# A change to a kernel

A Trainium2 kernel in raw Bass. Each change is traced through the code before it is run; then its result is given, and at the end why.

## The kernel

This version passes the check below. Parts that the changes do not touch are left out, as marked.

~~~python
from contextlib import ExitStack
import concourse.bass as bass
from concourse import mybir
F32 = mybir.dt.float32
F16 = mybir.dt.float16
I32 = mybir.dt.int32
ALU = mybir.AluOpType
ACT = mybir.ActivationFunctionType
AX = mybir.AxisListType
P = 128
# ... lines 11 to 23 stand in the diff
def build(nc, xT, x, h0T, wx, wh, bias, gateT, w_all, tok0, out):
    B, T, D = x.shape
    H = wh.shape[0]
    E = gateT.shape[2]
    KC = H // P
    TOK = B * T
    STEPS = P // B
    NBLK = T // STEPS
    PAIRS = NBLK // 2
    WIN = 2 * STEPS
    WCOL = w_all.shape[2]
    INNER = WCOL // (3 * KC)
# ... lines 36 to 41 stand in the diff
    RING = 4
    REGION = TOK + P
    ROW = 2 * H
    ROWP = H + PAD
    WINDOW = 2 * E
    FQ = 2 * (NBLK - FIRST)
    LEAST = FQ + 4
    QMAX = FQ + 2 * TOK // P + E - 1
    NQ = QMAX + 2 * WINDOW
# ... lines 51 to 57 stand in the diff
    with ExitStack() as ctx:
        def sb(name, shape, dt):
            return ctx.enter_context(nc.sbuf_tensor(name, shape, dt))
        def ps(name, shape, dt):
            return ctx.enter_context(nc.psum_tensor(name, shape, dt))
        def sem(name):
            return ctx.enter_context(nc.semaphore(name))
        w_hi = sb("w_hi", [P, E, WCOL], F16)
        w_lo = sb("w_lo", [P, E, WCOL], F16)
        w_hi_cols = w_hi[:].rearrange("p e c -> p (e c)")
        w_lo_cols = w_lo[:].rearrange("p e c -> p (e c)")
        ident32 = sb("ident32", [P, P], F32)
        ident16 = sb("ident16", [P, P], F16)
        tri = sb("tri", [P, P], F16)
        all1 = sb("all1", [P, P], F16)
        wx_sb = sb("wx_sb", [P, 2, H], F32)
        wh_hi = sb("wh_hi", [P, 2, H], F16)
        wh_lo = sb("wh_lo", [P, 2, H], F16)
        b_sb = sb("b_sb", [1, H], F32)
        ones = sb("ones", [1, STEPS], F32)
        h0 = sb("h0", [P, 2, B], F32)
        hi = sb("hi", [P, 2, 2, P], F16)
        lo = sb("lo", [P, 2, 2, P], F16)
        xt = sb("xt", [P, 2, 2, P], F32)
        gate_hi = sb("gate_hi", [P, 2, E], F16)
        gate_lo = sb("gate_lo", [P, 2, E], F16)
        rev = sb("rev", [P, E], F32)
        base = sb("base", [P, E], F32)
        seen = sb("seen", [P, 2, E], F16)
# ... lines 87 to 91 left out
        chosen = sb("chosen", [P, E], F16)
        rank = sb("rank", [P, E], F32)
        st = sb("st", [P, 8], F32)
# ... lines 95 to 97 left out
        rows16 = rows[:, :, 0:H].bitcast(F16)
        meta = rows[:, :, H:H + 2]
# ... lines 100 to 103 left out
        cut, at = {}, 0
        for name, n in dict(cmp=P, cnt=E, full=E, new=E, upto=E, step=E, had=E + 1, place=1, floor=1, qi=1, left=1,
                            ej=WINDOW, sj=WINDOW, gj=WINDOW, irow=WINDOW, qrow=NBLK, frow=NBLK, tri8=E * E).items():
            cut[name] = small[0:1, at:at + n]
            at += n
        cmp, cnt, full, new, upto, step_e, had, place, floor, qi, left, ej, sj, gj, irow, qrow, frow, tri8 = cut.values()
        qi, left = qi.bitcast(I32), left.bitcast(I32)
        tri8 = tri8.rearrange("p (a b) -> p a b", a=E)
        xrow = sb("xrow", [P, ROWP], F32)
        xrow16 = xrow[:, 0:H].bitcast(F16)
        xrow_meta = xrow[:, H:H + 2]
        x_T = sb("x_T", [P, 2 * KC, P], F16)
        meta_in = sb("meta_in", [P, 2], F32)
        place_now = sb("place_now", [P, 1], I32)
        weight_now = sb("weight_now", [P, 1], F32)
# ... lines 119 to 126 stand in the diff
        bank = [ps(f"bank{n}", [P, 512], F32) for n in range(8)]
        xw = bank[0:2]
        h32 = bank[2]
        p_y = bank[6]
        misc = bank[7]
        p_x = misc[:, 0:ROW // 2].bitcast(F16)
        p_rows = p_x
# ... lines 134 to 141 stand in the diff
        s_c = sem("consts_vector")
        s_cp = sem("consts_pool")
        s_padc = sem("pad_made")
# ... lines 145 to 158 left out
        s_ch = sem("chunk_hi")
        s_cl = sem("chunk_lo")
# ... lines 161 to 164 left out
        s_xtp = sem("tile_turned")
        s_xt = sem("tile_T")
        s_g = sem("gate_done")
# ... lines 168 to 174 stand in the diff
        s_mt = sem("meta_moved")
        s_y = sem("y_ready")
        s_scat = sem("y_added")
# ... lines 178 to 183 left out
        def is0(v):
            return isinstance(v, int) and v == 0
        def entry(eng, which, q):
            a = queue[0:1, which, q:q + 1] if isinstance(q, int) else queue[0:1, which, bass.ds(q, 1)]
# ... lines 188 to 196 stand in the diff
                        last=blk == NBLK - 1)
        def tiles_last(eng):
            eng.wait_ge(s_up, UP * (NBLK - UP_FROM + 1) + 1)
            return tiles_left(eng)
        @block.sync
        def _(sp):
            sp.dma_start(wh_sb, wh.rearrange("(k p) n -> p k n", p=P)).then_inc(s_w, 16)
            sp.dma_start(wx_sb[:], wx.rearrange("(k p) n -> p k n", p=P)).then_inc(s_w, 16)
            sp.dma_start(b_sb[:], bias).then_inc(s_w, 16)
            sp.dma_start(h0[:], h0T).then_inc(s_w, 16)
            sp.dma_start(gate_sb, gateT).then_inc(s_w, 16)
            sp.dma_start(tok[:], tok0).then_inc(s_w, 16)
            for i in range(2):
                sp.dma_start(xt[:, i], xT[:, :, i * P:(i + 1) * P]).then_inc(s_x[i], 16)
            def load_x(blk, i):
                sp.wait_ge(s_xw, blk + 1)
                sp.dma_start(xt[:, i], xT[:, :, bass.ds((blk + 2) * P, P)]).then_inc(s_x[i], 16)
            def load_tile(q):
                if not is0(q):
                    sp.wait_ge(s_xtp, q)
                    sp.wait_ge(s_mt, 3 * q - 2)
                row = entry(sp, 1, q)
                sp.dma_start(xrow[:], rows_dram[bass.ds(row, P), :]).then_inc(s_xrow, 16)
            def load_tile_a(blk):
                sp.wait_ge(s_up, UP * (blk - UP_FROM + 1))
                sp.wait_ge(s_sc, scattered)
                sp.reg_add(scattered, scattered, 32)
                load_tile(2 * (blk + 1 - FIRST))
            scattered = sp.alloc_register("scattered_count")
            sp.reg_mov(scattered, 32 * (FIRST - 1))
# ... lines 227 to 237 stand in the diff
            for n in range(WINDOW):
# ... lines 239 to 245 stand in the diff
                for i in range(2):
                    load_tile(2 * (pr * 2 + i - FIRST) + 1)
                    load_x(pr * 2 + i, i)
                    load_tile_a(pr * 2 + i)
            for i in range(2):
                load_tile(2 * (NBLK - 2 + i - FIRST) + 1)
                load_tile_a(NBLK - 2 + i)
            load_tile(FQ + 1)
            sp.wait_ge(s_up, UP * (NBLK - UP_FROM) + 2)
            for e in range(E):
                n = sp.value_load(counts_i[0:1, e:e + 1], min_val=0, max_val=TOK)
                sp.dma_start(rows_dram[bass.ds(n + e * REGION, P), :], pad[:]).then_inc(s_fill, 16)
            sp.wait_ge(s_fill, 16 * E)
            sp.wait_ge(s_sc, 32 * NBLK)
            sp.wait_ge(s_up, UP * (NBLK - UP_FROM + 1) + 1)
            m = tiles_left(sp)
            with sp.Fori(FQ + 2, m + LEAST) as q:
                load_tile(q)
            sp.wait_ge(s_scat_last, 16)
            sp.dma_start(out.rearrange("b t d -> (b t) d"), acc[0:TOK, :]).then_inc(s_out, 16)
            sp.wait_ge(s_out, 16)
        @block.tensor
        def _(pe):
            def xw_mm(i, p, q, start=False):
                m, k = q // 3, q % 3
                dst = xw[p][:, i * P:(i + 1) * P].rearrange("p (t c b) -> p t c b", c=2, b=B)[:, :, m, :]
                flags = dict(start=start, stop=False, skip_group_check=True)
                if k == 0:
                    return pe.matmul(dst, b_sb[0:1, m * P:(m + 1) * P], ones[0:1, :], **flags)
                mv = xt[:, i, k - 1, :].rearrange("p (t a b) -> p t a b", a=2, b=B)[:, :, p, :]
                return pe.matmul(dst, wx_sb[:, k - 1, m * P:(m + 1) * P], mv, **flags)
            def next_xw(blk, i, tt):
                for p in range(2):
                    if tt in XW_AT[p]:
                        q = XW_AT[p].index(tt)
                        if tt == min(XW_AT[0] + XW_AT[1]):
                            pe.wait_ge(s_x[1 - i], 16 * ((blk + 1) // 2 + 1) if isinstance(blk, int) else
                                       (blk - i) * 8 + 16 * (1 + i))
                        mm = xw_mm(1 - i, p, q)
                        if tt == max(XW_AT[0] + XW_AT[1]):
                            mm.then_inc(s_xw, 1)
            def route(i, gi, tt):
                if tt == 1:
                    n = 0
                    for k in range(2):
                        for hp, gp in ((hi, gate_hi), (hi, gate_lo), (lo, gate_hi)):
                            mm = pe.matmul(p_lg, hp[:, i, k, :], gp[:, k, :], start=(n == 0), stop=(n == 5))
                            n += 1
                    mm.then_inc(s_lg, 1)
                if tt in (4, 6):
                    pe.wait_ge(s_rt, gi * RT + 1)
                    src = hi if tt == 4 else lo
                    for k in range(2):
                        c = (0 if tt == 4 else H) + k * P
                        mm = pe.transpose(p_rows[:, c:c + P], src[:, i, k, :], ident16[:])
                    mm.then_inc(s_tr, 1)
                if tt == 14:
                    pe.wait_ge(s_rows, gi * 4 + 4)
                    pe.wait_ge(s_rt, gi * RT + 13)
                    pe.matmul(p_rank, tri[:], chosen[:], start=True, stop=False)
                    pe.matmul(p_rank, all1[:], seen[:, i, :], start=False, stop=True)
                    pe.matmul(p_cnt, all1[:], seen[:, 1 - i, :], start=False, stop=True,
                              skip_group_check=True).then_inc(s_rk, 1)
            def turn_x(q):
                pe.wait_ge(s_xrow, 16 * (q + 1))
# ... lines 311 to 361 stand in the diff
                pi, pt = (i, tt - 1) if tt else (1 - i, STEPS - 1)
                if tt in (2, 3):
                    pe.wait_ge(s_clr, 2 * blk + tt - 1)
                pe.wait_ge(s_hi, n + 1)
                for w in (wh_hi, wh_lo):
                    for m in range(2):
                        for k in range(2):
                            pe.matmul(preact(i, tt)[:, B * m:B * m + B], w[:, k, m * P:(m + 1) * P],
                                      hi[:, pi, k, B * pt:B * pt + B], start=False, stop=False, skip_group_check=True)
                pe.wait_ge(s_lo, n + 1)
                for m in range(2):
                    for k in range(2):
                        mm = pe.matmul(preact(i, tt)[:, B * m:B * m + B], wh_hi[:, k, m * P:(m + 1) * P],
                                       lo[:, pi, k, B * pt:B * pt + B], start=False, stop=False, skip_group_check=True)
                mm.then_inc(s_pre, 1)
                if not last:
# ... lines 378 to 388 stand in the diff
                if ahead and tt == TURN_X_AT[0]:
# ... lines 390 to 395 stand in the diff
                        step(pr * 2 + i, i, tt, **modes(pr, i))
            pe.wait_ge(s_prep, 6)
            pe.wait_ge(s_c, 3)
            pe.wait_ge(s_cp, 5)
            pe.wait_ge(s_x[0], 16)
            for p in range(2):
                for q in range(6):
                    mm = xw_mm(0, p, q, start=(q == 0))
            mm.then_inc(s_xw, 1)
            pair(0)
            pair(1)
# ... lines 407 to 453 stand in the diff
                    cols = slice((n % 2) * H, (n % 2 + 1) * H)
                    act.copy(rows16[:, n // 2, cols], p_rows[:, cols]).then_inc(s_rows, 1)
# ... lines 456 to 489 stand in the diff
                src = preact(i, tt).rearrange("p (c b) -> p c b", c=2)
                act.activation(hi[:, i, :, B * tt:B * tt + B], src, ACT.Tanh, scale=1 / SCALE).then_inc(s_hi, 1)
                act.activation(h32[:, 4 * (tt % 2):4 * (tt % 2) + 4], preact(i, tt), ACT.Tanh,
                               scale=1 / SCALE).then_inc(s_h32, 1)
# ... lines 494 to 509 stand in the diff
                        step(pr * 2 + i, i, tt, **modes(pr, i))
            act.wait_ge(s_w, 96)
            act.activation(st[:, 7:8], h0[:, 0, 0:1], ACT.Silu).then_inc(s_sil, 1)
            act.copy(hi[:, 1, :, P - B:P], h0[:]).then_inc(s_hi, 1)
            pair(0)
            pair(1)
# ... lines 516 to 548 stand in the diff
            def route(i, gi, tt):
                def done(k):
                    v.wait_ge(s_rt, gi * RT + k)
# ... lines 552 to 556 left out
                if tt == 3:
                    done(1)
                    op(v.tensor_reduce(st[:, 0:1], lg[:], AX.X, ALU.max))
                if tt == 4:
                    done(2)
                    op(v.scalar_tensor_tensor(out=pick[:], in0=lg[:], scalar=st[:, 0:1], in1=rev[:],
                                              op0=ALU.is_equal, op1=ALU.mult))
                if tt == 5:
                    done(3)
                    op(v.tensor_reduce(st[:, 4:5], pick[:], AX.X, ALU.max))
                if tt == 6:
                    done(4)
                    op(v.tensor_scalar(oh1[:], rev[:], st[:, 4:5], None, ALU.is_equal))
                if tt == 7:
                    done(5)
                    op(v.scalar_tensor_tensor(out=lg2[:], in0=oh1[:], scalar=NEG, in1=lg[:],
                                              op0=ALU.mult, op1=ALU.add))
                if tt == 8:
                    done(6)
                    op(v.tensor_reduce(st[:, 1:2], lg2[:], AX.X, ALU.max))
                if tt == 9:
                    done(7)
                    op(v.scalar_tensor_tensor(out=pick[:], in0=lg2[:], scalar=st[:, 1:2], in1=rev[:],
                                              op0=ALU.is_equal, op1=ALU.mult))
                if tt == 10:
                    done(8)
                    op(v.tensor_reduce(st[:, 4:5], pick[:], AX.X, ALU.max))
                    op(v.tensor_tensor(st[:, 5:6], st[:, 0:1], st[:, 1:2], ALU.subtract))
                if tt == 11:
                    done(10)
                    op(v.tensor_scalar(oh2[:], rev[:], st[:, 4:5], None, ALU.is_equal))
# ... lines 588 to 597 left out
                if tt == 16:
                    done(14)
                    op(v.tensor_tensor_reduce(pick[:], oh1[:], rank[:], 1.0, 0.0, ALU.mult, ALU.add, st[:, 2:3]))
                if tt == 17:
                    done(15)
                    op(v.tensor_tensor_reduce(pick[:], oh2[:], rank[:], 1.0, 0.0, ALU.mult, ALU.add, st[:, 3:4]))
# ... lines 604 to 606 left out
                    op(v.tensor_scalar(meta[:, 0, 1:2], st[:, 6:7], 0.5 / SCALE, 0.5 / SCALE, ALU.mult, ALU.add))
                if tt == 18:
                    op(v.tensor_scalar(meta[:, 1, 1:2], st[:, 6:7], -0.5 / SCALE, 0.5 / SCALE, ALU.mult, ALU.add))
                    op(v.tensor_copy(meta[:, :, 0:1], tok[:].unsqueeze(1).to_broadcast([P, 2, 1])))
                if tt == 19:
                    done(19)
                    op(v.tensor_scalar(tok[:], tok[:], float(STEPS), None, ALU.add))
                    v.wait_ge(s_rows, gi * 4 + 4)
                    op(v.tensor_copy(slot[:], st[:, 2:4]))
            def update(n, k, flush=False):
                if k == 15:
                    regs["at"] = v.value_load(qi, min_val=0, max_val=QMAX)
# ... lines 619 to 621 left out
                q3 = cmp[:, 0:E * NBLK].rearrange("p (e q) -> p e q", e=E)
# ... lines 623 to 627 left out
                elif k == 1:
                    o = v.tensor_tensor(q3, cnt.unsqueeze(2).to_broadcast([1, E, NBLK]),
                                        (frow if flush else qrow).unsqueeze(1).to_broadcast([1, E, NBLK]), ALU.is_ge)
                elif k == 2:
                    o = v.tensor_reduce(full, q3, AX.X, ALU.add)
                elif k == 3:
                    o = v.tensor_tensor(new, full, had[:, 0:E], ALU.subtract)
                elif k == 4:
                    o = v.tensor_tensor(e3, tri8, new.unsqueeze(1).to_broadcast([1, E, E]), ALU.mult)
                elif k == 5:
                    o = v.tensor_reduce(upto, e3, AX.X, ALU.add)
                elif k == 6:
                    o = v.tensor_tensor(j3, irow.unsqueeze(2).to_broadcast([1, WINDOW, E]), each(upto), ALU.is_ge)
                elif k == 7:
                    o = v.tensor_reduce(ej, j3, AX.X, ALU.add)
                elif k == 8:
                    o = v.tensor_tensor(step_e, had[:, 1:E + 1], had[:, 0:E], ALU.subtract)
                elif k == 9:
                    o = v.tensor_tensor(step_e, step_e, new, ALU.subtract)
                elif k == 10:
                    o = v.tensor_tensor(j3, j3, each(step_e), ALU.mult)
                elif k == 11:
                    o = v.tensor_reduce(sj, j3, AX.X, ALU.add)
                elif k == 12:
                    o = v.tensor_tensor(sj, sj, irow, ALU.add)
                elif k == 13:
                    o = v.tensor_scalar(sj, sj, had[:, 0:1], float(P), ALU.add, ALU.mult)
                elif k == 14:
                    o = v.scalar_tensor_tensor(out=gj, in0=ej, scalar=float(REGION), in1=sj,
                                               op0=ALU.mult, op1=ALU.add)
                elif k == 15:
                    o = v.tensor_scalar(queue[0:1, 0, bass.ds(regs["at"], WINDOW)], ej, float(E - 1), None, ALU.min)
                elif k == 16:
                    o = v.tensor_copy(queue[0:1, 1, bass.ds(regs["at"], WINDOW)], gj)
                elif k == 17:
                    o = v.tensor_copy(had[:, 0:E], full)
                elif k == 18:
                    o = v.tensor_scalar(floor, floor, 2.0, None, ALU.add)
                elif k == 19:
                    o = v.scalar_tensor_tensor(out=place, in0=upto[:, E - 1:E], scalar=place, in1=floor,
                                               op0=ALU.add, op1=ALU.max)
                elif k == 20:
                    o = v.tensor_copy(qi, place)
                else:
# ... lines 672 to 688 stand in the diff
                    v.wait_ge(s_mt, 3 * q)
                v.tensor_copy(meta_in[:], xrow_meta).then_inc(s_mt, 1)
            def shift(q):
                v.wait_ge(s_mt, 3 * q + 1)
                if not is0(q):
                    v.wait_ge(s_scat, 16 * q)
                v.tensor_copy(place_now[:], meta_in[:, 0:1]).then_inc(s_mt, 1)
# ... lines 696 to 710 stand in the diff
                v.wait_ge(s_h32, n + 1)
                v.tensor_tensor(lo[:, i, :, B * tt:B * tt + B],
                                h32[:, 4 * (tt % 2):4 * (tt % 2) + 4].rearrange("p (c b) -> p c b", c=2),
                                hi[:, i, :, B * tt:B * tt + B], ALU.subtract).then_inc(s_lo, 1)
                if tt < 2:
                    v.memset(xw[tt % 2][:, (1 - i) * P:(2 - i) * P], 0.0).then_inc(s_clr, 1)
                if routes:
                    route(1 - i, blk - 1, tt)
                    if not isinstance(blk, int) or blk >= UP_FROM:
                        if tt == 16:
                            update(blk - UP_FROM, 0)
# ... lines 722 to 742 stand in the diff
                        step(pr * 2 + i, i, tt, **modes(pr, i))
            v.memset(ones[:], 1.0).then_inc(s_c, 1)
            v.memset(all1[:], 1.0).then_inc(s_c, 1)
            v.memset(seen[:], 0.0).then_inc(s_c, 1)
# ... lines 747 to 753 stand in the diff
            v.tensor_scalar(gate_hi[:], gate_sb, SCALE, None, ALU.mult).then_inc(s_prep, 1)
            v.tensor_scalar(wx_sb[:], wx_sb[:], SCALE, None, ALU.mult).then_inc(s_prep, 1)
            v.tensor_scalar(b_sb[:], b_sb[:], SCALE, None, ALU.mult).then_inc(s_prep, 1)
            v.wait_ge(s_prep, 4)
            v.scalar_tensor_tensor(out=wh_lo[:], in0=wh_sb, scalar=SCALE, in1=wh_hi[:],
                                   op0=ALU.mult, op1=ALU.subtract).then_inc(s_prep, 1)
            v.scalar_tensor_tensor(out=gate_lo[:], in0=gate_sb, scalar=SCALE, in1=gate_hi[:],
                                   op0=ALU.mult, op1=ALU.subtract).then_inc(s_prep, 1)
            v.wait_ge(s_hi, 1)
            v.tensor_tensor(lo[:, 1, :, P - B:P], h0[:], hi[:, 1, :, P - B:P], ALU.subtract).then_inc(s_lo, 1)
            v.wait_ge(s_cp, 5)
            v.wait_ge(s_padc, 3)
            v.wait_ge(s_hid, 1)
            pair(0)
            pair(1)
# ... lines 769 to 808 stand in the diff
                return pool.iota(out, pattern, base=base_, channel_multiplier=mult,
                                 allow_small_or_imprecise_dtypes=True)
            pool.memset(ident32[:], 0.0).then_inc(s_cp, 1)
# ... lines 812 to 815 left out
            pool.affine_select(out=ident32[:], in_=ident32[:], compare_op=ALU.not_equal, fill=1.0, base=0,
# ... lines 817 to 822 left out
            pool.tensor_copy(ident16[:], ident32[:]).then_inc(s_cp, 1)
# ... lines 824 to 827 left out
            iota(qrow, [[P, NBLK]], P)
            iota(frow, [[P, NBLK]], 1)
            iota(pad[:, H:H + 1], [[0, 1]], TOK, 1).then_inc(s_padc, 1)
# ... lines 831 to 834 left out
            def scatter_rows():
                pool.wait_ge(s_cp, 5)
                pool.wait_ge(s_rt, routed)
                for k in range(2):
                    pool.indirect_dma_start(rows_dram, bass.IndirectOffsetOnAxis(ap=slot[:, k:k + 1], axis=0),
                                            rows[:, k, :], None).then_inc(s_sc, 16)
                pool.reg_add(routed, routed, RT)
            def add_results(s=s_scat):
                pool.wait_ge(s_acc, 16 * (2 + WINDOW))
                pool.wait_ge(s_y, ready)
                pool.indirect_dma_start(acc, bass.IndirectOffsetOnAxis(ap=place_now[:, 0:1], axis=0),
                                        y_sb[:], None, compute_op=ALU.add).then_inc(s, 16)
                pool.reg_add(ready, ready, 1)
            for _ in range(FIRST - 1):
                scatter_rows()
            with pool.Fori(FIRST, NBLK):
# ... lines 851 to 856 left out
            m = tiles_last(pool)
            with pool.Fori(FQ + 2, m + LEAST - 1):
# ... lines 859 to 892 left out
~~~

## The check

Each version is built for the chip and then run in the instruction-level simulator with its race detector on. The run must end, and the outputs must be finite and agree with the reference within bounds. A version can fail by a data race, a semaphore race, a deadlock, NaN or inf, wrong values, a read of memory that it has not written, or a refusal by the build. The simulator fills memory that was never written with NaN and refuses most reads of bytes that still belong to an earlier tile. The race detector takes semaphore waits and drains, with what follows from them, as order. Queue order serves between TensorE's matmuls and transposes, except in the row-tile case below; on another engine it does not order a compute instruction's write after an earlier compute instruction's read, whatever the distance. It also counts as data races, when nothing orders them, two engines on one PSUM bank and 32-partition quadrant, reads included; two matmuls from different row tiles of one tiling mode into one bank and quadrant; and two Pool instructions in which different Q7 cores both read or both write the same 16 partitions, the cores being counted from each operand's start partition. A wait on an engine's compute instruction covers its earlier compute instructions. Most reads of SBUF or PSUM bytes last written under another tensor's name are refused, padding included.

## Change 1, to the kernel above

~~~diff
--- before.py
+++ after.py
@@ -11,13 +11,16 @@
 SCALE = 16.0
 NEG = -3.0e38
 PAD = 8
-G_AT, U_AT = (8, 14), (11, 17)
-SILU_AT, MUL_AT = (11, 17), (14, 20)
-TURN_AT, HI_AT, LO_AT = (20, 23), (21, 24), (22, 25)
-DOWN_AT, Y_AT = 26, 32
-TILE_B = 24
-TURN_X_AT, X_OUT_AT = (57, 21), (58, 22)
-TAKE_AT, SHIFT_AT = (58, 24), (63, 48)
+ROWS_AT = (8, 9, 10, 11)
+TILE_AT = (2, 34)
+G_AT, U_AT = (0, 8), (4, 12)
+SILU_AT, MUL_AT = (4, 5, 12, 13), (8, 9, 16, 17)
+HI_AT, LO_AT = (10, 11, 18, 19), (11, 12, 19, 20)
+DOWN_AT = (16, 17, 18, 19, 22, 23, 24, 25)
+SHIFT_AT, Y_AT = 22, 27
+TURN_X_AT, X_OUT_AT = (61, 29), (62, 30)
+TAKE_AT = (61, 29)
+BURST_AT = range(22, 28)
 XW_AT = ((3, 5, 7, 25, 45, 49), (4, 22, 24, 46, 48, 56))
 UPDATE_AT = (26, 27, 28, 29, 30, 31, 32, 33, 34, 35, 36, 37, 39, 40, 41, 42, 43, 45, 47, 50, 51, 52)
 FIRST = 4
@@ -36,6 +39,7 @@
     HALF = INNER // 2
     IC = INNER // P
     HC = IC // 2
+    QC = IC // 4 * P
     GU = KC * 2 * INNER
     CHUNK = 512
     NCH = E * WCOL // CHUNK
@@ -51,7 +55,7 @@
     RT = 21
     UP = len(UPDATE_AT)
     UP_FROM = 2
-    assert KC == 2 and B == 2 and HALF == 512 and NCH <= STEPS + 36 and FIRST % 2 == 0
+    assert KC == 2 and B == 2 and HALF == 512 and 2 * NCH <= 3 * STEPS and FIRST % 2 == 0
     rows_dram = nc.dram_tensor("expert_rows", (E * REGION + WINDOW * P, ROWP), F32, kind="Internal").ap()
     acc = nc.dram_tensor("accumulated", (TOK + P, H), F32, kind="Internal").ap()
     w_cols = w_all.rearrange("p e c -> p (e c)")
@@ -119,8 +123,8 @@
         y_sb = sb("y_sb", [P, H], F32)
         arena = sb("arena", [P, 2 * INNER], F32)
         hid = arena[:, 0:INNER]
-        hT_hi = arena[:, INNER:INNER + INNER // 2].bitcast(F16).rearrange("p (c t) -> p c t", c=IC)
-        hT_lo = arena[:, INNER + INNER // 2:2 * INNER].bitcast(F16).rearrange("p (c t) -> p c t", c=IC)
+        hT_hi = arena[:, INNER:INNER + INNER // 2].bitcast(F16)
+        hT_lo = arena[:, INNER + INNER // 2:2 * INNER].bitcast(F16)
         stage = arena[:].rearrange("p (a c) -> p a c", a=RING)
         wh_sb = stage[:, 0, :].rearrange("p (k n) -> p k n", k=2)
         gate_sb = stage[:, 1, 0:2 * E].rearrange("p (k e) -> p k e", k=2)
@@ -134,8 +138,9 @@
         p_lg = misc[:, 0:E]
         p_rank = misc[:, 256:256 + E]
         p_cnt = misc[:, 320:320 + E]
-        BETWEEN = dict(g=(bank[3], bank[3]), u=(bank[4], bank[4]), h=(bank[5], bank[5]))
-        AFTER = dict(g=(bank[3], bank[0]), u=(bank[4], bank[1]), h=(bank[5], bank[2]))
+        BETWEEN = dict(g=(bank[3], bank[3]), u=(bank[4], bank[4]))
+        AFTER = dict(g=(bank[3], bank[0]), u=(bank[4], bank[1]))
+        spare = bank[5]
         s_w = sem("weights_in")
         s_x = [sem("x_in0"), sem("x_in1")]
         s_st = [sem(f"stage_in{n}") for n in range(RING)]
@@ -168,7 +173,6 @@
         s_u = sem("up_done")
         s_sil = sem("silu_done")
         s_hid = sem("hidden_done")
-        s_th = sem("hidden_turned")
         s_hhi = sem("hT_hi_done")
         s_hlo = sem("hT_lo_done")
         s_d = sem("down_done")
@@ -188,9 +192,11 @@
             return eng.value_load(a, min_val=0, max_val=(E - 1, E * REGION + (WINDOW - 1) * P)[which])
         def tiles_left(eng):
             return eng.value_load(left, min_val=0, max_val=QMAX - LEAST)
-        def chunk_of(t):
-            n = t if t < STEPS else (t - 28 if t >= STEPS + 28 else None)
-            return n if n is not None and n < NCH else None
+        def split_of(blk, tt):
+            n = blk * STEPS + tt - 4 if isinstance(blk, int) else -1
+            return n if 0 <= n < 2 * NCH else None
+        def half_stage(n):
+            return stage[:, n // 2 % RING, (n % 2) * CHUNK // 2:(n % 2 + 1) * CHUNK // 2]
         def modes(pr, i):
             blk = pr * 2 + i if isinstance(pr, int) else None
             return dict(routes=blk != 0, tiles=blk is None or blk >= FIRST, ahead=blk is None or blk >= FIRST - 1,
@@ -227,11 +233,10 @@
             sp.wait_ge(s_prep, 6)
             for c in range(NCH):
                 if c >= RING:
-                    sp.wait_ge(s_cl, c - RING + 1)
+                    sp.wait_ge(s_cl, 2 * (c - RING + 1))
                 sp.dma_start(stage[:, c % RING], w_cols[:, c * CHUNK:(c + 1) * CHUNK]).then_inc(s_st[c % RING], 16)
-                if c == STEPS:
-                    load_x(0, 0)
-            load_x(1, 1)
+                if c in (16, 48, 80):
+                    load_x((c - 16) // 32, (c - 16) // 32 % 2)
             sp.dma_start(acc[0:TOK, :], x.rearrange("b t d -> (b t) d")).then_inc(s_acc, 16)
             sp.wait_ge(s_padc, 3)
             sp.dma_start(acc[TOK:TOK + P, :], pad[:, 0:H]).then_inc(s_acc, 16)
@@ -239,7 +244,6 @@
                 a = E * REGION + n * P
                 sp.dma_start(rows_dram[a:a + P, :], pad[:]).then_inc(s_acc, 16)
             sp.wait_ge(s_acc, 16 * (2 + WINDOW))
-            load_x(2, 0)
             load_x(3, 1)
             load_tile_a(3)
             with sp.Fori(FIRST // 2, PAIRS - 1) as pr:
@@ -311,51 +315,51 @@
                 for c in range(2 * KC):
                     mm = pe.transpose(p_x[:, c * P:(c + 1) * P], xrow16[:, c * P:(c + 1) * P], ident16[:])
                 mm.then_inc(s_xtp, 1)
-            def gate_up(e, up, h, banks, n0, n1):
-                prods = [(xpart, w, k) for k in range(KC) for xpart, w in ((k, w_hi), (KC + k, w_hi), (k, w_lo))]
-                dst = banks["u" if up else "g"][h]
-                for n in range(n0, n1):
-                    xpart, w, k = prods[n]
-                    a = k * 2 * INNER + up * INNER + h * HALF
-                    rhs = w[:, bass.ds(e, 1), a:a + HALF].rearrange("p a c -> p (a c)")
-                    mm = pe.matmul(dst[:], x_T[:, xpart, :], rhs, start=(n == 0), stop=(n == 3 * KC - 1),
-                                   skip_group_check=True)
-                if n1 == 3 * KC:
+            def gate_up(e, up, c, banks):
+                h, a = c // HC, up * INNER + c * P
+                dst = banks["u" if up else "g"][h][:, (c % HC) * P:(c % HC + 1) * P]
+                n = 0
+                for k in range(KC):
+                    for w, xpart in ((w_hi, k), (w_hi, KC + k), (w_lo, k)):
+                        lhs = w[:, bass.ds(e, 1), k * 2 * INNER + a:k * 2 * INNER + a + P]
+                        mm = pe.matmul(dst, lhs.rearrange("p a c -> p (a c)"), x_T[:, xpart, :],
+                                       start=(n == 0), stop=(n == 3 * KC - 1), skip_group_check=True)
+                        n += 1
+                if c % HC == HC - 1:
                     mm.then_inc(s_u if up else s_g, 1)
-            def turn_hidden(q, h, banks):
-                pe.wait_ge(s_hid, 2 * q + h + 2)
-                if h and banks is BETWEEN:
-                    pe.wait_ge(s_hlo, 2 * q + 1)
-                for c in range(HC):
-                    a = h * HALF + c * P
-                    mm = pe.transpose(banks["h"][h][:, c * P:(c + 1) * P], hid[:, a:a + P], ident32[:])
-                mm.then_inc(s_th, 1)
-            def down(e, q, n0, n1):
-                if n0 == 0:
-                    pe.wait_ge(s_hlo, 2 * q + 2)
-                parts = ((hT_hi, w_hi), (hT_hi, w_lo), (hT_lo, w_hi))
-                for n in range(n0, n1):
-                    c, (hp, w) = n // 3, parts[n % 3]
+            def down(e, q, c):
+                if c % HC == 0:
+                    pe.wait_ge(s_hlo, 4 * q + 6 + 2 * (c // HC))
+                for n, (hp, w) in enumerate(((hT_hi, w_hi), (hT_hi, w_lo), (hT_lo, w_hi))):
                     rhs = w[:, bass.ds(e, 1), GU + c * H:GU + (c + 1) * H].rearrange("p a c -> p (a c)")
-                    mm = pe.matmul(p_y[:, 0:H], hp[:, c, :], rhs, start=(n == 0), stop=(n == 3 * IC - 1))
-                if n1 == 3 * IC:
+                    mm = pe.matmul(p_y[:, 0:H], hp[:, c * P:(c + 1) * P], rhs, start=(c == 0 and n == 0),
+                                   stop=(c == IC - 1 and n == 2))
+                if c == IC - 1:
                     mm.then_inc(s_d, 1)
+            def keep_warm(n):
+                while n > 0:
+                    pe.matmul(spare[:, 0:min(n, 4) * P], wh_hi[:, 0, 0:P], w_hi_cols[:, 0:min(n, 4) * P],
+                              start=True, stop=True, skip_group_check=True)
+                    n -= 4
             experts = {}
             def tile(blk, a, tt):
                 q = 2 * (blk - FIRST) + a
-                for h in range(2):
-                    for up, at in ((0, G_AT[h]), (1, U_AT[h])):
-                        if at <= tt < at + 3:
-                            if tt == at:
-                                if h == 0 and not up:
-                                    pe.wait_ge(s_xt, q + 1)
-                                    experts[a] = entry(pe, 0, q)
-                                pe.wait_ge(s_hid if up else s_sil, 2 * q + h + 1)
-                            gate_up(experts[a], up, h, BETWEEN, 2 * (tt - at), 2 * (tt - at) + 2)
-                    if tt == TURN_AT[h]:
-                        turn_hidden(q, h, BETWEEN)
-                if DOWN_AT <= tt < DOWN_AT + 6:
-                    down(experts[a], q, 4 * (tt - DOWN_AT), 4 * (tt - DOWN_AT) + 4)
+                busy = False
+                for up in range(2):
+                    at = (G_AT, U_AT)[up]
+                    for h in range(2):
+                        if tt == at[h]:
+                            if h == 0 and not up:
+                                pe.wait_ge(s_xt, 2 * q + 2)
+                                experts[a] = entry(pe, 0, q)
+                            pe.wait_ge(s_hid if up else s_sil, 4 * q + 2 * h + 1)
+                        if at[h] <= tt < at[h] + HC:
+                            gate_up(experts[a], up, HC * h + tt - at[h], BETWEEN)
+                            busy = True
+                if tt in DOWN_AT:
+                    down(experts[a], q, DOWN_AT.index(tt))
+                    busy = True
+                return busy
             def step(blk, i, tt, routes, tiles, ahead, last):
                 t = i * STEPS + tt
                 n = blk * STEPS + tt
@@ -378,11 +382,15 @@
                     next_xw(blk, i, tt)
                 if routes:
                     if tt == 1 and tiles:
-                        pe.wait_ge(s_xt, 2 * (blk - FIRST) + 1)
+                        pe.wait_ge(s_xt, 4 * (blk - FIRST) + 2)
                     route(1 - i, blk - 1, tt)
                 if tiles:
-                    tile(blk, 0, tt)
-                    tile(blk, 1, tt - TILE_B)
+                    a = tile(blk, 0, tt - TILE_AT[0])
+                    b = tile(blk, 1, tt - TILE_AT[1])
+                    if tt in BURST_AT:
+                        keep_warm(5 if a or b else 9)
+                    elif not (a or b) and tt != 1:
+                        keep_warm(6)
                     if tt == TURN_X_AT[1]:
                         pe.wait_ge(s_up, UP * (blk - UP_FROM) + 1)
                         turn_x(2 * (blk - FIRST) + 1)
@@ -390,6 +398,8 @@
                     if not tiles:
                         pe.wait_ge(s_up, UP * (blk - UP_FROM) + 1)
                     turn_x(2 * (blk + 1 - FIRST))
+                if ahead and not tiles and tt >= STEPS - 8:
+                    keep_warm(9)
             def pair(pr):
                 for i in range(2):
                     for tt in range(STEPS):
@@ -407,47 +417,47 @@
             with pe.Fori(FIRST // 2, PAIRS - 1) as pr:
                 pair(pr)
             pair(PAIRS - 1)
-            def all_gate_up(q):
+            def all_gate_up(q, halves=(0, 1)):
+                if 0 in halves:
+                    experts[0] = entry(pe, 0, q)
+                    pe.wait_ge(s_xt, 2 * q + 2)
+                    pe.wait_ge(s_hid, 4 * q + 1)
+                for h in halves:
+                    for up in range(2):
+                        for c in range(HC):
+                            gate_up(experts[0], up, h * HC + c, AFTER)
+            def all_down(q, turn=None):
                 e = entry(pe, 0, q)
-                pe.wait_ge(s_xt, q + 1)
-                pe.wait_ge(s_hid, 2 * q + 1)
-                for h in range(2):
-                    for up in range(2):
-                        gate_up(e, up, h, AFTER, 0, 3 * KC)
-            def all_down(q):
-                down(entry(pe, 0, q), q, 0, 3 * IC)
-            def all_turn(q):
-                for h in range(2):
-                    turn_hidden(q, h, AFTER)
+                for c in range(IC):
+                    if c == HC and turn is not None:
+                        turn_x(turn)
+                    down(e, q, c)
             pe.wait_ge(s_hi, T + 1)
             pe.wait_ge(s_lo, T + 1)
-            pe.wait_ge(s_xt, FQ + 1)
-            for tt in (1, 4, 6):
-                route(1, NBLK - 1, tt)
-            all_gate_up(FQ)
+            pe.wait_ge(s_xt, 2 * FQ + 2)
+            route(1, NBLK - 1, 1)
+            all_gate_up(FQ, (0,))
+            route(1, NBLK - 1, 4)
+            route(1, NBLK - 1, 6)
+            all_gate_up(FQ, (1,))
             route(1, NBLK - 1, 14)
-            all_turn(FQ)
             pe.wait_ge(s_up, UP * (NBLK - UP_FROM) + 1)
             turn_x(FQ + 1)
             all_down(FQ)
             all_gate_up(FQ + 1)
             m = tiles_last(pe)
             turn_x(FQ + 2)
-            all_turn(FQ + 1)
             with pe.Fori(FQ + 2, m + LEAST - 1) as q:
                 all_gate_up(q)
-                turn_x(q + 1)
-                all_down(q - 1)
-                all_turn(q)
+                all_down(q - 1, q + 1)
             all_gate_up(m + LEAST - 1)
             all_down(m + LEAST - 2)
-            all_turn(m + LEAST - 1)
             all_down(m + LEAST - 1)
         @block.scalar
         def _(act):
             def route(gi, tt):
-                if 7 <= tt < 11:
-                    n = tt - 7
+                if tt in ROWS_AT:
+                    n = ROWS_AT.index(tt)
                     act.wait_ge(s_tr, gi * 2 + 2)
                     if n == 0 and not is0(gi):
                         act.wait_ge(s_sc, gi * 32)
@@ -456,34 +466,36 @@
                 if tt == 12:
                     act.wait_ge(s_rt, gi * RT + 10)
                     act.activation(st[:, 6:7], st[:, 5:6], ACT.Tanh, scale=0.5 / SCALE).then_inc(s_tanh, 1)
-            def x_out(q):
-                act.wait_ge(s_xtp, q + 1)
-                act.copy(x_T[:].rearrange("p c t -> p (c t)"), p_x[:, 0:ROW]).then_inc(s_xt, 1)
-            def silu(q, h, banks):
-                act.wait_ge(s_g, 2 * q + 1 + h)
-                act.activation(hid[:, h * HALF:(h + 1) * HALF], banks["g"][h][:], ACT.Silu,
-                               scale=1 / SCALE).then_inc(s_sil, 1)
-            def hidden_hi(q, h, banks):
-                act.wait_ge(s_th, 2 * q + 1 + h)
-                act.copy(hT_hi[:, h * HC:(h + 1) * HC, :].rearrange("p c t -> p (c t)"),
-                         banks["h"][h][:]).then_inc(s_hhi, 1)
+            def x_out(q, parts=(0, 1)):
+                for n in parts:
+                    act.wait_ge(s_xtp, q + 1)
+                    act.copy(x_T[:, KC * n:KC * (n + 1), :].rearrange("p c t -> p (c t)"),
+                             p_x[:, KC * n * P:KC * (n + 1) * P]).then_inc(s_xt, 1)
+            def silu(q, j, banks):
+                if j % 2 == 0:
+                    act.wait_ge(s_g, 2 * q + 1 + j // 2)
+                act.wait_ge(s_hlo, 4 * q + j + 1)
+                act.activation(hid[:, j * QC:(j + 1) * QC], banks["g"][j // 2][:, (j % 2) * QC:(j % 2 + 1) * QC],
+                               ACT.Silu, scale=1 / SCALE).then_inc(s_sil, 1)
+            def hidden_hi(q, j):
+                act.wait_ge(s_hid, 4 * q + j + 2)
+                act.copy(hT_hi[:, j * QC:(j + 1) * QC], hid[:, j * QC:(j + 1) * QC]).then_inc(s_hhi, 1)
             def weigh(q):
                 act.wait_ge(s_d, q + 1)
                 act.wait_ge(s_mt, 3 * q + 3)
                 act.activation(y_sb[:], p_y[:, 0:H], ACT.Copy, scale=weight_now[:, 0:1]).then_inc(s_y, 1)
             def tile(blk, a, tt):
                 q = 2 * (blk - FIRST) + a
-                for h in range(2):
-                    if tt == SILU_AT[h]:
-                        silu(q, h, BETWEEN)
-                    if tt == HI_AT[h]:
-                        hidden_hi(q, h, BETWEEN)
+                if tt in SILU_AT:
+                    silu(q, SILU_AT.index(tt), BETWEEN)
+                if tt in HI_AT:
+                    hidden_hi(q, HI_AT.index(tt))
                 if tt == Y_AT:
                     weigh(q)
-            def split(c):
+            def split(n):
+                c, cols = n // 2, slice(n * CHUNK // 2, (n + 1) * CHUNK // 2)
                 act.wait_ge(s_st[c % RING], 16 * (c // RING + 1))
-                act.activation(w_hi_cols[:, c * CHUNK:(c + 1) * CHUNK], stage[:, c % RING], ACT.Copy,
-                               scale=SCALE).then_inc(s_ch, 1)
+                act.activation(w_hi_cols[:, cols], half_stage(n), ACT.Copy, scale=SCALE).then_inc(s_ch, 1)
             def step(blk, i, tt, routes, tiles, ahead, last):
                 n = blk * STEPS + tt
                 act.wait_ge(s_pre, n + 1)
@@ -494,16 +506,14 @@
                 if routes:
                     route(blk - 1, tt)
                 if tiles:
-                    tile(blk, 0, tt)
-                    tile(blk, 1, tt - TILE_B)
-                    if tt == X_OUT_AT[1]:
-                        x_out(2 * (blk - FIRST) + 1)
-                if ahead and tt == X_OUT_AT[0]:
-                    x_out(2 * (blk + 1 - FIRST))
-                if isinstance(blk, int) and blk < 2:
-                    c = chunk_of(n)
-                    if c is not None:
-                        split(c)
+                    tile(blk, 0, tt - TILE_AT[0])
+                    tile(blk, 1, tt - TILE_AT[1])
+                    if 0 <= tt - X_OUT_AT[1] < 2:
+                        x_out(2 * (blk - FIRST) + 1, (tt - X_OUT_AT[1],))
+                if ahead and 0 <= tt - X_OUT_AT[0] < 2:
+                    x_out(2 * (blk + 1 - FIRST), (tt - X_OUT_AT[0],))
+                if split_of(blk, tt) is not None:
+                    split(split_of(blk, tt))
             def pair(pr):
                 for i in range(2):
                     for tt in range(STEPS):
@@ -516,33 +526,31 @@
             with act.Fori(FIRST // 2, PAIRS - 1) as pr:
                 pair(pr)
             pair(PAIRS - 1)
-            for tt in range(7, 11):
+            def all_silu(q):
+                for j in range(4):
+                    silu(q, j, AFTER)
+            def all_hi(q):
+                for j in range(4):
+                    hidden_hi(q, j)
+            for tt in ROWS_AT:
                 route(NBLK - 1, tt)
             route(NBLK - 1, 12)
-            for h in range(2):
-                silu(FQ, h, AFTER)
-            for h in range(2):
-                hidden_hi(FQ, h, AFTER)
+            all_silu(FQ)
+            all_hi(FQ)
             x_out(FQ + 1)
             weigh(FQ)
-            for h in range(2):
-                silu(FQ + 1, h, AFTER)
+            all_silu(FQ + 1)
             m = tiles_last(act)
             x_out(FQ + 2)
-            for h in range(2):
-                hidden_hi(FQ + 1, h, AFTER)
+            all_hi(FQ + 1)
             with act.Fori(FQ + 2, m + LEAST - 1) as q:
-                silu(q, 0, AFTER)
-                silu(q, 1, AFTER)
+                all_silu(q)
                 x_out(q + 1)
                 weigh(q - 1)
-                hidden_hi(q, 0, AFTER)
-                hidden_hi(q, 1, AFTER)
-            silu(m + LEAST - 1, 0, AFTER)
-            silu(m + LEAST - 1, 1, AFTER)
+                all_hi(q)
+            all_silu(m + LEAST - 1)
             weigh(m + LEAST - 2)
-            hidden_hi(m + LEAST - 1, 0, AFTER)
-            hidden_hi(m + LEAST - 1, 1, AFTER)
+            all_hi(m + LEAST - 1)
             weigh(m + LEAST - 1)
         @block.vector
         def _(v):
@@ -672,17 +680,16 @@
                     o = v.tensor_scalar(left, place, -float(LEAST), 0.0, ALU.add, ALU.max)
                 o.then_inc(s_up, 1)
             regs = {}
-            def times_up(q, h, banks):
-                v.wait_ge(s_sil, 2 * q + 2 + h)
-                v.wait_ge(s_u, 2 * q + 1 + h)
-                part = hid[:, h * HALF:(h + 1) * HALF]
-                v.scalar_tensor_tensor(out=part, in0=banks["u"][h][:], scalar=1 / SCALE, in1=part,
-                                       op0=ALU.mult, op1=ALU.mult).then_inc(s_hid, 1)
-            def hidden_lo(q, h, banks):
-                v.wait_ge(s_hhi, 2 * q + 1 + h)
-                cs = slice(h * HC, (h + 1) * HC)
-                v.tensor_tensor(hT_lo[:, cs, :].rearrange("p c t -> p (c t)"), banks["h"][h][:],
-                                hT_hi[:, cs, :].rearrange("p c t -> p (c t)"), ALU.subtract).then_inc(s_hlo, 1)
+            def times_up(q, j, banks):
+                v.wait_ge(s_sil, 4 * q + 2 + j)
+                v.wait_ge(s_u, 2 * q + 1 + j // 2)
+                part = hid[:, j * QC:(j + 1) * QC]
+                v.scalar_tensor_tensor(out=part, in0=banks["u"][j // 2][:, (j % 2) * QC:(j % 2 + 1) * QC],
+                                       scalar=1 / SCALE, in1=part, op0=ALU.mult, op1=ALU.mult).then_inc(s_hid, 1)
+            def hidden_lo(q, j):
+                v.wait_ge(s_hhi, 4 * q + j + 1)
+                cols = slice(j * QC, (j + 1) * QC)
+                v.tensor_tensor(hT_lo[:, cols], hid[:, cols], hT_hi[:, cols], ALU.subtract).then_inc(s_hlo, 1)
             def take(q):
                 v.wait_ge(s_xrow, 16 * (q + 1))
                 if not is0(q):
@@ -696,15 +703,16 @@
                 v.tensor_copy(weight_now[:], meta_in[:, 1:2]).then_inc(s_mt, 1)
             def tile(blk, a, tt):
                 q = 2 * (blk - FIRST) + a
-                for h in range(2):
-                    if tt == MUL_AT[h]:
-                        times_up(q, h, BETWEEN)
-                    if tt == LO_AT[h]:
-                        hidden_lo(q, h, BETWEEN)
-            def split(c):
-                v.wait_ge(s_ch, c + 1)
-                cols = slice(c * CHUNK, (c + 1) * CHUNK)
-                v.scalar_tensor_tensor(out=w_lo_cols[:, cols], in0=stage[:, c % RING], scalar=SCALE,
+                if tt in MUL_AT:
+                    times_up(q, MUL_AT.index(tt), BETWEEN)
+                if tt in LO_AT:
+                    hidden_lo(q, LO_AT.index(tt))
+                if tt == SHIFT_AT:
+                    shift(q)
+            def split(n):
+                v.wait_ge(s_ch, n + 1)
+                cols = slice(n * CHUNK // 2, (n + 1) * CHUNK // 2)
+                v.scalar_tensor_tensor(out=w_lo_cols[:, cols], in0=half_stage(n), scalar=SCALE,
                                        in1=w_hi_cols[:, cols], op0=ALU.mult, op1=ALU.subtract).then_inc(s_cl, 1)
             def step(blk, i, tt, routes, tiles, ahead, last):
                 n = blk * STEPS + tt
@@ -722,21 +730,14 @@
                         if tt in UPDATE_AT[1:]:
                             update(blk - UP_FROM, UPDATE_AT.index(tt))
                 if tiles:
-                    tile(blk, 0, tt)
-                    tile(blk, 1, tt - TILE_B)
+                    tile(blk, 0, tt - TILE_AT[0])
+                    tile(blk, 1, tt - TILE_AT[1])
                     if tt == TAKE_AT[1]:
                         take(2 * (blk - FIRST) + 1)
-                    if tt == SHIFT_AT[1]:
-                        shift(2 * (blk - FIRST) + 1)
-                if ahead:
-                    if tt == TAKE_AT[0]:
-                        take(2 * (blk + 1 - FIRST))
-                    if tt == SHIFT_AT[0]:
-                        shift(2 * (blk + 1 - FIRST))
-                if isinstance(blk, int) and blk < 2:
-                    c = chunk_of(n)
-                    if c is not None:
-                        split(c)
+                if ahead and tt == TAKE_AT[0]:
+                    take(2 * (blk + 1 - FIRST))
+                if split_of(blk, tt) is not None:
+                    split(split_of(blk, tt))
             def pair(pr):
                 for i in range(2):
                     for tt in range(STEPS):
@@ -747,7 +748,7 @@
             v.memset(rows[:, :, H:], 0.0)
             v.memset(had, 0.0)
             v.memset(place, 0.0)
-            v.memset(qi.bitcast(F32), 0.0)
+            v.memset(qi.bitcast(F32), 0.0).then_inc(s_hlo, 4)
             v.memset(floor, -2.0).then_inc(s_hid, 1)
             v.wait_ge(s_w, 96)
             v.tensor_scalar(wh_hi[:], wh_sb, SCALE, None, ALU.mult).then_inc(s_prep, 1)
@@ -769,40 +770,39 @@
             with v.Fori(FIRST // 2, PAIRS - 1) as pr:
                 pair(pr)
             pair(PAIRS - 1)
+            def all_times_up(q):
+                for j in range(4):
+                    times_up(q, j, AFTER)
+            def all_lo(q):
+                for j in range(4):
+                    hidden_lo(q, j)
             for tt in range(2, 14):
                 route(1, NBLK - 1, tt)
-            for h in range(2):
-                times_up(FQ, h, AFTER)
+            all_times_up(FQ)
             for tt in range(15, 20):
                 route(1, NBLK - 1, tt)
             last = NBLK - UP_FROM
             update(last, 0)
             v.wait_ge(s_up, UP * last + 1)
             v.tensor_copy(counts_i[:], cnt).then_inc(s_up, 1)
+            all_lo(FQ)
+            shift(FQ)
             take(FQ + 1)
-            for h in range(2):
-                hidden_lo(FQ, h, AFTER)
             for k in range(1, UP):
                 update(last, k, flush=True)
+            all_times_up(FQ + 1)
+            m = tiles_last(v)
+            all_lo(FQ + 1)
             shift(FQ + 1)
-            for h in range(2):
-                times_up(FQ + 1, h, AFTER)
-            m = tiles_last(v)
             take(FQ + 2)
-            for h in range(2):
-                hidden_lo(FQ + 1, h, AFTER)
             with v.Fori(FQ + 2, m + LEAST - 1) as q:
-                times_up(q, 0, AFTER)
-                times_up(q, 1, AFTER)
+                all_times_up(q)
+                all_lo(q)
                 shift(q)
                 take(q + 1)
-                hidden_lo(q, 0, AFTER)
-                hidden_lo(q, 1, AFTER)
-            times_up(m + LEAST - 1, 0, AFTER)
-            times_up(m + LEAST - 1, 1, AFTER)
+            all_times_up(m + LEAST - 1)
+            all_lo(m + LEAST - 1)
             shift(m + LEAST - 1)
-            hidden_lo(m + LEAST - 1, 0, AFTER)
-            hidden_lo(m + LEAST - 1, 1, AFTER)
         @block.gpsimd
         def _(pool):
             def iota(out, pattern, base_, mult=0):
~~~

### Trace

1. The diff, in order.
- Constants: new slot tables; `TILE_AT=(2,34)`; `BURST_AT`.
- `QC`, and the assert `2*NCH <= 3*STEPS`.
- `hT_hi`/`hT_lo` become flat views of `arena`; bank 5 becomes `spare`; `s_th` goes.
- `split_of`/`half_stage`: weight splits in half chunks.
- sync: `s_cl` count doubled, `load_x` moved into the chunk loop.
- tensor: `gate_up` swaps operands and writes transposed chunks; `turn_hidden` goes; `keep_warm` is new; tail reordered.
- scalar: `x_out` in two parts, `silu`/`hidden_hi` in quarters.
- vector: `times_up`/`hidden_lo` in quarters, `shift` moved, `s_hlo` seeded with 4.

2. Geometry. HALF=512 gives INNER=1024, IC=8, HC=4, QC=256. H=256, STEPS=64, GU=4096, WCOL=6144. With E=8 NCH is 96, so `2 * NCH <= 3 * STEPS` reads 192<=192. Splits run from step 4 to step 195, which is block 3, tt 3, inside the unrolled pairs. Tiles begin in block 4, so all weights are split by then.

3. Is the swapped product still right? Stationary is `w[:, e, k*2*INNER + up*INNER + c*P ...+P]`, moving is `x_T[:, xpart, :]`. The output is inner index on partitions by tokens. The pairs hi·hi, hi·lo and lo·hi remain. `down` takes `hp[:, c*P:(c+1)*P]` as stationary and rows `GU + c*H`, giving tokens by H. The hidden transpose is no longer needed. Each chunk's `start` clears the bank's bits, but a chunk ends before the next starts, and finished data stays. A chunk's six fp16 products add into one slice of 128 float32 columns, and the HC=4 slices of a half fit one bank.

4. Seeds and counts for q.
- `s_hid` and `s_sil` start at 1, `s_hlo` at 4, `s_hhi` at 0.
- `silu` j waits `s_hlo` 4q+j+1: quarter j of tile q-1 has been subtracted, so `hid` is free. At q=0, j=3 needs 4, the seed.
- `times_up` waits `s_sil` 4q+2+j and `s_u` 2q+1+j//2.
- `hidden_hi` waits `s_hid` 4q+j+2; `hidden_lo` waits `s_hhi` 4q+j+1.
- `down` waits 4q+6 at c=0 and 4q+8 at c=4, two and four quarters.
All agree. An increment of 4 on a compute instruction is unusual; the Trainium skill's overview says compute semaphores go by 1, but whether the builder refuses 4 is not shown.

5. Banks 3 and 4 inside blocks. PE gate half 1 at offset 8 waits `s_sil` 4q+3: silu j0 and j1 (offsets 4, 5) finished reading bank 3. Up half 1 at 12 waits `s_hid` 4q+3: times_up j0, j1 at 8, 9. The next tile's gate waits 4(q+1)+1. No overlap of engines on a bank. Offsets are also feasible: gate 0–3, silu 4, up 4–7, mul 8, hi 10, lo 11–12, down 16.

6. Does `hidden_hi(q)` overwrite `hT_hi` while `down(q-1)` reads it? In blocks the chain s_hid ← s_u(q) follows `down(q-1)` on PE (tile 1's down ends at tt 59, tile 0's at 27). In the tail `all_gate_up(q)` precedes `all_down(q-1)`, so s_u does not cover it. There scalar runs `weigh(q-1)`, waiting `s_d` q, before `all_hi(q)`. For FQ+1, `weigh(FQ)` stands earlier; for the last tile, `weigh(m + LEAST - 2)`. `hT_lo` follows through `s_hhi`. Covered.

7. `p_y`: `all_down(q-1)` restarts bank 6 after `s_hlo` of q-1, which needs `all_hi(q-1)`, queued after `weigh(q-2)`. The final down follows `weigh(L-1)` the same way.

8. Bank 7 and `x_T`. `turn_x` at 29 and 61, `x_out` parts at 30/31 and 62/63, each raising `s_xt`, so 2 per tile. Waits are 2q+2 and `4 * (blk - FIRST) + 2`, the same number. At 29 the `s_up` wait covers the rank and count reads. `x_T` is overwritten at 30, after PE's gate/up reads ended at tt 17; tile 1's end at 49, before 62. In the tail `turn_x(q+1)` follows `all_gate_up(q)`, which waited for both parts of `x_out(q)`.

9. `shift` and `take`. Tile 0: shift tt 24, take of tile 1 at 29, shift 56, take next at 61. `take` waits `s_mt` 3q, the previous shift's total. `shift(q)` waits `s_scat` 16q, so `y_sb`, `place_now` and `weight_now` are free; `weigh` at 29 and 61 waits 3q+3. The unprinted pool loop issues the adds, and the earlier code already needed each add sooner than the moved shifts do.

10. Tail cycle check, loop trip q. `turn_x(q+1)` in mid-down needs row q+1; sync needs `s_xtp` q+1 and `s_mt` 3q+1, both from the previous trip. Scalar `x_out(q+1)` needs that turn; `weigh(q-1)` needs the down and `shift(q-1)`, the previous trip; then `all_hi(q)` lets vector run `all_lo(q)`. For FQ: `all_gate_up(FQ,(1,))` precedes route 14, which feeds vector's route 15 after `all_times_up(FQ)`. `all_lo(FQ+1)` needs `turn_x(FQ+2)`, whose load needs all updates, queued earlier on vector. No cycle. Minimum trips: m=0 gives one, q=FQ+2.

11. Sync. Chunk c waits both halves of c-4: `2*(c-RING+1)`. `load_x(0,0)` at c=16 falls near step 30; `load_x(1,1)` at c=48 near step 94, needing `s_xw` 2 from step 56, used at 131; `load_x(2,0)` at c=80 near 158, used at 195. `load_x(3,1)` needs `s_xw` 4 at step 184, used at 259. No stall loop.

12. `keep_warm` reads `wh_hi` and the first 512 columns of `w_hi`, written by scalar at steps 4 and 5; its first call is block 3, tt 56, behind `s_hi` waits. It writes bank 5, which no engine reads. At most 512 columns per matmul.

13. `silu` first writes `hid` over the stage bytes in block 4; it waits `s_g`, and PE had waited `s_lo` past vector's last split. Same tensor `arena`, so no name fault.

14. Tail banks 0 and 1: `s_hi` and `s_lo` at T+1 cover the last preact readers, `s_lo` through `s_h32`.

15. Forecast: no fault found. The riskiest access is the tail's `hT_hi` overwrite, closed by `weigh(q-1)` before `all_hi(q)`; remaining doubt is the seed of 4 and the register offset on stationary operands, on which the printed lines show no refusal.

Verdict before the run: it passes the check (chance of passing: 84 in 100).

### Result

The version passed the check.

## Why change 1 passed

A near version failed with a data race:

~~~text
RaceCondition: Single-core race (core 0)
WRITE(st) without proper synchronization with prior op WRITE(st) which is DVE instruction #9, but this WRITE is only synchronized with DVE instructions through #0.
Prior Instruction I-17200 : DVE Memset out=[dt.float32@st_set+7:[[8, 128], [1, 1]]] mode=Const constant=0  update:S[hT_lo_done]+=4
Current Instruction I-14400 : ACT Activation wait:S[weights_in]>=96 out=[dt.float32@st_set+7:[[8, 128], [1, 1]]] in=[dt.float32@h0_set:[[4, 128], [1, 1]], 0, 1, 0] func=ActivationFunctionType.Silu  update:S[silu_done]++1
~~~

From that version to this one:

~~~diff
--- before.py
+++ after.py
@@ -749,8 +749,6 @@
             v.memset(had, 0.0)
             v.memset(place, 0.0)
-            v.memset(qi.bitcast(F32), 0.0)
+            v.memset(qi.bitcast(F32), 0.0).then_inc(s_hlo, 4)
             v.memset(floor, -2.0).then_inc(s_hid, 1)
-            v.wait_ge(s_hid, 1)
-            v.memset(st[:, 7:8], 0.0).then_inc(s_hlo, 4)
             v.wait_ge(s_w, 96)
             v.tensor_scalar(wh_hi[:], wh_sb, SCALE, None, ALU.mult).then_inc(s_prep, 1)
~~~

The new `act.wait_ge(s_hlo, 4 * q + j + 1)` in `silu` asks for 1 to 4 at q=0, each before `hidden_lo` has run on that quarter j, so a seed of 4 is needed. This version puts it on `v.memset(qi.bitcast(F32), 0.0).then_inc(s_hlo, 4)`, a write that already stood there. No printed ScalarE instruction writes `qi`.

The near version put the seed on an added `v.memset(st[:, 7:8], 0.0)`. At its start ScalarE runs `act.activation(st[:, 7:8], h0[:, 0, 0:1], ACT.Silu)` behind only `act.wait_ge(s_w, 96)`, which DMAs raise. The message names this pair: the DVE Memset on `st` column 7 carrying `S[hT_lo_done]+=4`, and the ACT Activation waiting on `S[weights_in]>=96`, synchronized with DVE only through #0. The near version's `v.wait_ge(s_hid, 1)` held back VectorE alone. Without that memset, the Silu is the only printed write of the column.

The deciding rule, from the check and the message, is that two engines writing the same bytes need a wait between them; the Trainium skill likewise calls the engines independent unless a semaphore orders them. The seed's count was the same in both versions; only the instruction carrying it differed, besides the near version's `v.wait_ge(s_hid, 1)`.

The larger reorderings also hold: in the tail, `weigh(q - 1)` waits `s_d` at q before `all_hi(q)` overwrites `hT_hi`.

On a chip. No chip run of this version is shown, and a pass in the simulator leaves that open.

The trace in hindsight. Step 4 decided it: seeds 1, 1 and 4 fit the first `silu`, `times_up` and `gate_up` waits, and its counts recount correctly. The gap is that step 4 checked how much the seed adds, not which bytes the instruction carrying it writes, and never compared them with the early ScalarE Silu write of `st[:, 7:8]`. Step 6's `hT_hi` order, through `s_d`, is sound. The pass settles, for build and simulator, both doubts of step 15: the increment of 4 and the register offset on stationary operands. Step 2's E=8 is a guess, since E is not printed (NCH=96 follows from it, at the limit of the assert). Step 9 leans on Pool loop lines left out.

To carry over. When a change seeds a semaphore from an existing or added instruction, check the bytes that instruction writes against other engines' early accesses, as well as the count it adds; here a start-up write on ScalarE waited only for DMAs.
